# A change to a kernel

A Trainium2 kernel in Tile for eight cores. Each change is traced through the code before it is run; then its result is given, and at the end why.

## The inputs

From the reference program:

~~~python
kernel_name = 'mk_audio_tower_d1_tok_audfeat512_r4_ba0586'
~~~

The reference program's inputs, by name, type and shape, before any split over the cores:

~~~text
x: bfloat16 [16, 8008, 1]
L0_tok_W: bfloat16 [128, 64]
L0_tok_pos_embed: bfloat16 [1, 250, 128]
L0_attn_A: bfloat16 [2, 128, 16]
L0_attn_D_skip: bfloat16 [2, 128]
L0_attn_WB: bfloat16 [2, 128, 16]
L0_attn_bB: bfloat16 [2, 16]
L0_attn_WC: bfloat16 [2, 128, 16]
L0_attn_bC: bfloat16 [2, 16]
L0_attn_Wdt: bfloat16 [2, 128, 128]
L0_attn_bdt: bfloat16 [2, 128]
L0_attn_Wlin: bfloat16 [2, 128, 128]
L0_attn_blin: bfloat16 [2, 128]
L0_attn_Wdec: bfloat16 [128, 128]
L0_attn_bdec: bfloat16 [128]
L0_ffn_Wr: bfloat16 [128, 8]
L0_ffn_br: bfloat16 [8]
L0_ffn_W1: bfloat16 [8, 128, 512]
L0_ffn_b1: bfloat16 [8, 512]
L0_ffn_W2: bfloat16 [8, 512, 128]
L0_ffn_b2: bfloat16 [8, 128]
~~~

## The kernel

This version passes the check below. Parts that the changes do not touch are left out, as marked.

~~~python
from concourse import mybir, bass
from concourse.masks import make_identity
from concourse.mybir import AluOpType as ALU, ActivationFunctionType as ACT
BF = mybir.dt.bfloat16
HF = mybir.dt.float16
F32 = mybir.dt.float32
L = 249
P = 125
LP = 2 * P
D, N, E, FF = 128, 16, 8, 512
NG = 16
XL = 8008
def input_shard_spec():
    return {"x": (("core_a", "core_b", "hbm"), None, None)}
class Plan:
# ... lines 16 to 22 stand in the diff
            self.readers.setdefault(k, []).append(t["n"])
        for k in w:
            t["deps"].update(self.readers.pop(k, ()))
            if k in self.writer:
# ... lines 27 to 85 stand in the diff
    out = outs[0]
    V, S, G, T = nc.vector, nc.scalar, nc.gpsimd, nc.tensor
    x, pos = ins["x"], ins["L0_tok_pos_embed"]
    def dram(t, offset, ap):
        a = t[tuple(slice(None) for _ in t.shape)]
        return bass.AP(a.tensor, offset, ap)
    with tc.sbuf_pool(name="const", bufs=1) as cp, tc.sbuf_pool(name="work", bufs=1) as wp, \
            tc.psum_pool(name="ps", bufs=1) as pp, tc.tile_pool(name="dr", bufs=1, space=bass.MemoryType.DRAM) as dp:
        def ct(shape, dt, name):
            return cp.tile(shape, dt, name=name)
        bufs_of = {"W": 4, "O": 1, "G": 1, "H": 1, "X": 1}
        def bank(shape, tag, name):
            return pp.tile(shape, F32, name=name, tag=tag, bufs=bufs_of[tag])
        S.preload_act_table_set("natural_log_exp_and_others")
# ... lines 100 to 102 left out
        ident = ct([128, 128], BF, "ident")
        make_identity(nc, ident[:])
        wdt = ct([D, 2, D], BF, "wdt")
        wlin = ct([D, 2, D], BF, "wlin")
        wb = ct([D, 2, N], BF, "wb")
        wc = ct([D, 2, N], BF, "wc")
        at = ct([D, 2, N], BF, "at")
        wdec = ct([D, D], BF, "wdec")
        vb = ct([2, 128], BF, "vb")
        vr = ct([8, 128], BF, "vr")
        w1 = ct([D, E, FF], BF, "w1")
        w1z = ct([D, E, FF], BF, "w1z")
        w1p = ct([D, E, FF], HF, "w1p")
        w2 = ct([128, E, 4, D], BF, "w2")
        b2r = ct([E, D], BF, "b2r")
        wr = ct([D, E], BF, "wr")
        wrz = ct([D, E], BF, "wrz")
        wrp = ct([D, E], HF, "wrp")
        bdr = ct([1, D], BF, "bdr")
        Q = nc.sync
# ... lines 123 to 127 left out
        Q.dma_start(out=xr[:, 0, :, :], in_=dram(x, 0, [[32, P], [32 * P, 2], [1, 64]]))
        Q.dma_start(out=post[:], in_=pos[0, :, :].rearrange("(q p) d -> p q d", q=2))
        Q.dma_start(out=wtok[:], in_=ins["L0_tok_W"][:, :])
        Q.dma_start(out=vb[:], in_=ins["L0_attn_bdt"][:, :])
        Q.dma_start(out=at[:], in_=ins["L0_attn_A"].rearrange("i k e -> k i e"))
        Q.dma_start(out=wdt[:], in_=ins["L0_attn_Wdt"].rearrange("i k e -> k i e"))
        Q.dma_start(out=xr[:P - 1, 1, :, :], in_=dram(x, XL, [[32, P - 1], [32 * P, 2], [1, 64]]))
        Q.dma_start(out=wb[:], in_=ins["L0_attn_WB"].rearrange("i k e -> k i e"))
        Q.dma_start(out=xr[P - 1:P, 1, 0, :], in_=dram(x, XL + 32 * (P - 1), [[32, 1], [1, 64]]))
        Q.dma_start(out=wc[:], in_=ins["L0_attn_WC"].rearrange("i k e -> k i e"))
        Q.dma_start(out=vr[4:6, :].rearrange("p (j n) -> p j n", n=N), in_=dram(ins["L0_attn_bB"], 0, [[N, 2], [0, 8], [1, N]]))
        Q.dma_start(out=vr[6:8, :].rearrange("p (j n) -> p j n", n=N), in_=dram(ins["L0_attn_bC"], 0, [[N, 2], [0, 8], [1, N]]))
        Q.dma_start(out=vr[0:2, :], in_=ins["L0_attn_D_skip"][:, :])
        Q.dma_start(out=vr[2:4, :], in_=ins["L0_attn_blin"][:, :])
        def load_up(e):
            W = ins["L0_ffn_W1"]
            Q.dma_start(out=w1[1:, e:e + 2, :], in_=dram(W, e * D * FF + FF, [[FF, D - 1], [D * FF, 2], [1, FF]]))
            Q.dma_start(out=w1z[1:, e:e + 2, :], in_=dram(W, e * D * FF, [[0, D - 1], [D * FF, 2], [1, FF]]))
# ... lines 146 to 162 stand in the diff
        z = ct([128, 248], BF, "z")
        G.memset(z[:], 0.0)
        G.memset(z[:, 120:128], 1.0)
        G.affine_select(out=z[:, 120:128], in_=z[:, 120:128], compare_op=ALU.is_ge, fill=0.0, base=0,
                        pattern=[[-16, 8]], channel_multiplier=1)
        G.affine_select(out=z[:, 120:128], in_=z[:, 120:128], compare_op=ALU.is_ge, fill=0.0, base=15,
                        pattern=[[16, 8]], channel_multiplier=-1)
        NA = 4
        a_t = [ct([128, 4, L], F32, f"a{k}") for k in range(NA)]
        a_l = [ct([128, 8, P], F32, f"al{k}") for k in range(4)]
        for a in a_t + a_l:
            G.memset(a[:, :, 0:1], 0.0)
        yb = [[ct([128, LP], HF, f"yb{i}{b}") for b in range(2)] for i in range(2)]
        rb = [[ct([128, LP], HF, f"rb{i}{b}") for b in range(2)] for i in range(2)]
        xn2 = [ct([P, 2, D], HF, f"xn2{b}") for b in range(2)]
        for i in range(2):
            G.memset(xn2[i][:, :, 0:1], 1.0)
            for b in range(2):
                G.memset(rb[i][b][:, L:], 0.0)
        sela = ct([128, 2, 128, N], BF, "sela")
        wbrep = ct([D, 2, 8, N], BF, "wbrep")
        wcrep = ct([D, 2, 8, N], BF, "wcrep")
        cols = ct([128, 8], F32, "cols")
        bdt = ct([128, 2], F32, "bdt")
        nbdt = ct([128, 2], F32, "nbdt")
        dgd = ct([128, 2, 128], BF, "dgd")
        wf = ct([D, D], HF, "wf")
        brow = ct([1, D], HF, "brow")
        blb = ct([128, 1], BF, "blb")
        wlt = ct([D, D], BF, "wlt")
        wt = ct([64, D], BF, "wt")
        xt = ct([64, 2, 2, P], BF, "xt")
# ... lines 195 to 204 stand in the diff
            return 0.065 + 0.00104 * n
        def vcost(n):
            return 0.07 + 0.00052 * n
        def acost(n, ptr=0):
            return 0.052 + 0.000833 * n + 0.093 * ptr
        def gcost(n):
            return 0.01 + 0.00217 * n
        def psum(key, tag, shape, name):
            R[key] = bank(shape, tag, name)
            return R[key]
        def matmul_px(b):
            px = psum(("px", b), "W", [64, 2, P], "px")
            for q in range(2):
                mm(px[:, q, :], xr[:, b, q, :], ident[:P, :P], q == 0, q == 1)
        def matmul_pw():
            T.matmul(psum("pw", "G", [64, D], "pw")[:], lhsT=wtok[:], rhs=ident[:], start=True, stop=True)
        def tok(h, b, close):
            for q in range(2):
                mm(h[:, q, :], xt[:, b, q, :], wt[:], q == 0, False)
            mm(h.rearrange("p q d -> p (q d)"), ident[:P, :P], post[:].rearrange("p q d -> p (q d)"), False, close)
# ... lines 225 to 247 left out
        def s0_part(k):
            V.tensor_copy(s0[:, 64 * k:64 * k + 64], ident[:, 64 * k:64 * k + 64].unsqueeze(2).to_broadcast([128, 64, N]))
        def sel(i, g):
            V.tensor_tensor(sela[:, i, g * 8:g * 8 + 32], s0[:, g * 8:g * 8 + 32], at[:, i].unsqueeze(1).to_broadcast([128, 32, N]), ALU.mult)
        add("T", 0.12, -10, matmul_pw, w=["pw"], alloc=[("G", "pw")], after=11.4)
        add("S", 0.16, -10, lambda: S.copy(wt[:], R["pw"][:]), r=["pw"], w=["wt"], uses=["pw"])
        for b in range(2):
            k = ("px", b)
            add("T", 0.21, -10 + 3 * b, lambda b=b: matmul_px(b), w=[k], alloc=[("W", k)], after=(11.0, 13.5)[b])
            add("V", 0.33, -10 + 3 * b, lambda b=b: V.tensor_copy(xt[:, b], R["px", b][:]), r=[k], w=[("xt", b)], uses=[k])
            def h1(b=b):
                tok(psum(("h1", b), "HX"[b], [P, 2, D], "h1")[:], b, True)
            add("T", 0.55, -10 + 3 * b, h1, r=[("xt", b), "wt"], w=[("h1", b)], alloc=[("HX"[b], ("h1", b))])
            ln_tasks(f"t{b}", lambda b=b: R["h1", b], (0, 1), xn[b], 0, -9 + 3 * b, ("h1", b), ("h1", b), ("xn", b))
            def py(b=b):
                p = psum(("py", b), "W", [128, 512], "py")
                for q in range(2):
                    mm(p[:, q * P:q * P + P], xn[b][:, q, :], ident[:P, :P], q == 0, q == 1)
            add("T", 0.42, -9 + 3 * b, py, r=[("xn", b)], w=[("py", b)], alloc=[("W", ("py", b))])
            add("S", 0.26, -9 + 3 * b, lambda b=b: S.copy(yb[0][b][:], R["py", b][:, :LP]), r=[("py", b)], w=[("y", 0, b)], uses=[("py", b)])
        for k in range(2):
# ... lines 269 to 277 stand in the diff
        def f():
            V.tensor_copy(bdt[:], R["pvb"][:])
            V.tensor_scalar(nbdt[:], bdt[:], -1.0, 30.0, ALU.mult, ALU.add)
        add("V", 0.26, -9.2, f, r=["pvb"], w=["bdt"], uses=["pvb"])
        def f():
            T.matmul(psum("pv", "O", [128, 8], "pv")[:], lhsT=vr[:], rhs=ident[:8, :8], start=True, stop=True)
        add("T", 0.11, -8, f, w=["pv"], alloc=[("O", "pv")], after=16.3)
        add("V", 0.08, -8, lambda: V.tensor_copy(cols[:], R["pv"][:]), r=["pv"], w=["cols"], uses=["pv"])
        for k, (wsrc, wdst) in enumerate(((wb, wbrep), (wc, wcrep))):
            add("G", 0.34, -9, lambda a=wsrc, c=wdst: G.tensor_copy(c[:], a[:].unsqueeze(2).to_broadcast([D, 2, 8, N])), w=[("wrep", k)], after=14.0 + 0.6 * k)
        for i in range(2):
            add("G", 0.58, (-7, 5)[i], lambda i=i: G.tensor_scalar(dgd[:, i, :], ident[:], cols[:, i:i + 1], None, ALU.mult), r=["cols"], w=[("dgd", i)])
            for g in range(0, 16, 4):
                add("V", 0.34, (-8 if g == 0 else -3) if i == 0 else 3 + g / 4, lambda i=i, g=g: sel(i, g), r=[("s0", g // 8)], w=[("sela", i, g // 4)], after=13.3)
# ... lines 292 to 333 stand in the diff
                    T.matmul(psum(kk, "W", [128, 512], "pbc")[:, :L], lhsT=wrep[:, i].rearrange("k j n -> k (j n)"), rhs=yv, start=True, stop=True)
# ... lines 335 to 388 stand in the diff
                        pu = psum(uk, "W", [128, 512], "pu")
# ... lines 390 to 402 stand in the diff
                    if h == 0:
# ... lines 404 to 414 stand in the diff
                        R["ht", s] = wide("ht", 4, ng, n)
                    z0, z1 = h * q, h * q + q
# ... lines 417 to 423 stand in the diff
                    if x == 0:
                        R["hc", s] = wide("hc", 4, ng, n)
                    {"G": G, "V": V}[eng].tensor_tensor(R["hc", s][:, k:k1, c0:], R["ht", s][:, k:k1, c0:], cb[:, lo:hi].unsqueeze(1).to_broadcast([128, k1 - k, hi - lo]), ALU.mult)
                m = (k1 - k) * (hi - lo)
                dep = [("ht", s, k * parts // ng)] + ([("ht", s, 1)] if k1 > ng // 2 and parts == 2 else [])
                add(eng, gcost(m) if eng == "G" else vcost(m), s, f, r=dep + [("bc", 1, i, b)] + ([("hc", s, 0)] if x else []) * 0, w=[("hc", s, x)], uses=[("htr", s)] + ([("hcr", s)] if x else []), alloc=[("hc", ("hcr", s))] if x == 0 else [])
            for x, (eng, k, k1) in enumerate(cuts):
                def f(k=k, k1=k1, x=x):
                    if s % 4 == 0 and x == 0:
                        psum(("po", i, b), "O", [128, 512], "po")
                        mm(R["po", i, b][:, :L], dgd[:, i, :], yv, True, False)
                    po = R["po", i, b]
                    for c in range(k, k1):
# ... lines 437 to 444 stand in the diff
        def jt(j, shape, name, dt=F32):
            return wp.tile(shape, dt, name=f"{name}_{j[0]}{j[1]}")
        def head_pre(b, pr):
            def f():
                h2 = psum(("h2", b), "HX"[b], [P, 2, D], "h2")
                tok(h2[:], b, False)
                mm(h2[:], ones[:, :P], brow[:].unsqueeze(1).to_broadcast([1, 2, D]), False, False)
            add("T", 0.65, pr, f, r=[("xt", b), "wt", "wf"], w=[("h2", b, 0), ("h2", b, 1)], alloc=[("HX"[b], ("h2", b))])
        def job(j, hp, mp, last):
            b, q0, n = j
            qs = range(q0, q0 + n)
            hk = ("h2", b)
            hq = [("h2", b, q) for q in qs]
            nm = f"{b}{q0}"
            jc = WARM
            def h2s():
                return R[hk][:, q0:q0 + n, :]
# ... lines 462 to 468 stand in the diff
                pq = psum(("pq", nm), "G", [128, 512], "pq")
                for k, q in enumerate(qs):
                    mm(pq[:, k * P:k * P + P], xn2[b][:, q, :], ident[:P, :P], k == 0, k == n - 1)
            add("T", 0.1 * n, hp, f, r=[("xn2", nm)], w=[("pq", nm)], alloc=[("G", ("pq", nm))])
            xm = jt(j, [128, n * P], "xm", HF)
            add("S", acost(n * P), hp, lambda: S.copy(xm[:], R["pq", nm][:, :n * P]), r=[("pq", nm)], w=[("xm", nm)], uses=[("pq", nm)])
            rp = hp + 0.3
            def f():
                pr = psum(("pr", nm), "G", [P, n, E], "pr")
                for k in range(n):
# ... lines 479 to 485 stand in the diff
                    V.max(mx[:, k, :], lg[:, k, :])
            add("V", 0.08 * n, rp, f, r=[("lg", nm)], w=[("mx", nm)])
            def f():
                V.tensor_tensor(ex[:], lg[:], mx[:, :, 0:1].to_broadcast([P, n, E]), ALU.subtract)
                V.tensor_tensor(mk[:], lg[:], mx[:, :, 1:2].to_broadcast([P, n, E]), ALU.is_ge)
            add("V", 0.17, rp, f, r=[("lg", nm), ("mx", nm)], w=[("ex", nm), ("mk", nm)])
            add("S", 0.11, rp, lambda: S.activation(ex[:], ex[:], ACT.Exp), r=[("ex", nm)], w=[("ex", nm)])
            add("V", 0.09, rp, lambda: V.reduce_sum(sm[:], ex[:], axis=mybir.AxisListType.X), r=[("ex", nm)], w=[("sm", nm)])
# ... lines 494 to 514 stand in the diff
                    def f(c=c, pk=pk, w1v=w1v):
                        ph = psum(pk, "W", [128, 512], "ph")
# ... lines 517 to 542 stand in the diff
            mine = jt(j, [P, n, D], "mine", BF)
            every = jt(j, [P, 8, n, D], "every", BF)
            add("S", acost(n * D), mp + 0.9, lambda: S.copy(mine[:], h2s()), r=hq + [("h2j", nm)], w=[("mine", nm)], uses=[hk])
            def f():
                with tc.collective(replica_groups=[list(range(8))], shared_outs=[every[:]], sems=1) as cc:
                    (recv,) = cc.sems
                    cc.remote_dma_broadcast_einops(every[:].rearrange("p r q d -> p r (q d)"), mine[:].rearrange("p q d -> p (q d)"), remote_sem=recv, repeat="R p f -> S p R f")
                    cc.wait_inc(recv, 16, acquire=[every[:]])
                ob = out.rearrange("(r b) l d -> b l r d", b=2)[b]
                for k, q in enumerate(qs):
# ... lines 553 to 581 stand in the diff
~~~

## The check

Each version is built for the chip and then run in the instruction-level simulator with its race detector on. The run must end, and the outputs must be finite and agree with the reference within bounds. A version can fail by a data race, a semaphore race, a deadlock, NaN or inf, wrong values, a read of memory that it has not written, or a refusal by the build. The simulator fills memory that was never written with NaN and refuses most reads of bytes that still belong to an earlier tile. Tile gives a tile its slot at its first write; tiles of one tag take their slots in the order in which the code first writes them, while other ready work may be reordered; a deadlock over slots is found when the kernel is built. The race detector takes semaphore waits and drains, with what follows from them, as order. Queue order serves between TensorE's matmuls and transposes, except in the row-tile case below; on another engine it does not order a compute instruction's write after an earlier compute instruction's read, whatever the distance. It also counts as data races, when nothing orders them, two engines on one PSUM bank and 32-partition quadrant, reads included; two matmuls from different row tiles of one tiling mode into one bank and quadrant; and two Pool instructions in which different Q7 cores both read or both write the same 16 partitions, the cores being counted from each operand's start partition. A wait on an engine's compute instruction covers its earlier compute instructions. Most reads of SBUF or PSUM bytes last written under another tensor's name are refused, padding included.

## Change 1, to the kernel above

~~~diff
--- before.py
+++ after.py
@@ -16,7 +16,8 @@
     def __init__(self, rings):
         self.rings, self.tasks, self.writer, self.readers, self.allocs, self.users = rings, [], {}, {}, {t: [] for t in rings}, {}
     def add(self, eng, cost, prio, fn, r=(), w=(), alloc=(), uses=(), lag=0.0, after=0.0):
-        t = dict(eng=eng, cost=cost, prio=prio, fn=fn, deps=set(), lag=lag, after=after, n=len(self.tasks), ring=[])
+        engs = eng if isinstance(eng, dict) else {eng: cost}
+        t = dict(engs=engs, eng=None, any=isinstance(eng, dict), prio=prio, fn=fn, deps=set(), lag=lag, after=after, n=len(self.tasks), ring=list(alloc))
         for k in r:
             if k in self.writer:
                 t["deps"].add(self.writer[k])
@@ -27,59 +28,67 @@
                 t["deps"].add(self.writer[k])
             self.writer[k] = t["n"]
         t["deps"].discard(t["n"])
-        for tag, key in alloc:
-            a = self.allocs[tag]
-            t["ring"].append((tag, key))
-            a.append(key)
+        for _, key in alloc:
             self.users[key] = [t["n"]]
         for key in uses:
             self.users[key].append(t["n"])
         self.tasks.append(t)
     def run(self):
-        free, start, end, order = {}, {}, {}, []
+        tasks, free, start, end = self.tasks, {}, {}, {}
         taken = {tag: [] for tag in self.rings}
-        todo = list(range(len(self.tasks)))
-        def ready(t):
-            at = max(free.get(t["eng"], 0.0), t["after"])
+        todo = list(range(len(tasks)))
+        def gate(u, eng, raw):
+            o = tasks[u]
+            if o["eng"] == eng:
+                return end[u] + (0.0 if eng == "T" or not raw else 0.12) + o["lag"]
+            return end[u] + 0.2 + o["lag"]
+        def ready(t, eng):
+            at = max(free.get(eng, 0.0), t["after"])
             for d in t["deps"]:
                 if d not in end:
                     return None
-                o = self.tasks[d]
-                same = o["eng"] == t["eng"]
-                at = max(at, end[d] + o["lag"] + ((0.0 if t["eng"] == "T" else 0.12) if same else 0.2))
+                at = max(at, gate(d, eng, True))
             for tag, key in t["ring"]:
                 k = len(taken[tag]) - self.rings[tag]
                 if k >= 0:
                     for u in self.users[taken[tag][k]]:
                         if u not in end:
                             return None
-                        at = max(at, end[u] + (0.0 if self.tasks[u]["eng"] == t["eng"] else 0.2))
+                        at = max(at, gate(u, eng, False))
             return at
         while todo:
+            cands = {}
+            for n in todo:
+                t = tasks[n]
+                if any(d not in end for d in t["deps"]):
+                    continue
+                for eng, cost in t["engs"].items():
+                    at = ready(t, eng)
+                    if at is not None:
+                        cands.setdefault(eng, []).append((at, t["prio"], n, cost))
+            assert cands, [tasks[n]["prio"] for n in todo[:20]]
             best = None
-            first = {}
-            for n in todo:
-                t = self.tasks[n]
-                at = ready(t)
-                if at is None:
-                    continue
-                first.setdefault(t["eng"], []).append((at, t["prio"], n))
-            assert first, [self.tasks[n]["prio"] for n in todo[:20]]
-            for eng, c in first.items():
-                lo = min(a for a, _, _ in c)
-                at, prio, n = min((p, a, n) for a, p, n in c if a <= lo + 0.05)[1], 0, min((p, a, n) for a, p, n in c if a <= lo + 0.05)[2]
-                if best is None or at < best[0]:
-                    best = (at, n)
-            at, n = best
-            t = self.tasks[n]
-            start[n], end[n] = at, at + t["cost"]
-            free[t["eng"]] = end[n]
+            for eng, c in cands.items():
+                lo = min(a for a, *_ in c)
+                pick = min((x for x in c if x[0] <= lo + 0.05), key=lambda x: (x[1], x[0], x[2]))
+                for x in sorted(c, key=lambda x: (x[1], x[0], x[2])):
+                    if x[1] >= pick[1] - 0.2:
+                        break
+                    if x[0] < pick[0] + 0.5 * pick[3]:
+                        pick = x
+                        break
+                if best is None or (pick[0], pick[0] + pick[3]) < best[:2]:
+                    best = (pick[0], pick[0] + pick[3], pick[2], eng)
+            at, fin, n, eng = best
+            t = tasks[n]
+            t["eng"], start[n], end[n] = eng, at, fin
+            free[eng] = fin
             for tag, key in t["ring"]:
                 taken[tag].append(key)
-            order.append(n)
             todo.remove(n)
-        for n in sorted(order, key=lambda n: (start[n], n)):
-            self.tasks[n]["fn"]()
+        for n in range(len(tasks)):
+            t = tasks[n]
+            t["fn"](t["eng"]) if t["any"] else t["fn"]()
         return start, end
 def kernel(tc, ins, outs):
     nc = tc.nc
@@ -146,17 +155,6 @@
         Q.dma_start(out=w1[0:1, :, :], in_=dram(ins["L0_ffn_b1"], 0, [[E * FF, 1], [1, E * FF]]))
         load_up(0)
         load_up(2)
-        Q.dma_start(out=wlin[:], in_=ins["L0_attn_Wlin"].rearrange("i k e -> k i e"))
-        Q.dma_start(out=wdec[:], in_=ins["L0_attn_Wdec"][:, :])
-        Q.dma_start(out=bdr[:], in_=dram(ins["L0_attn_bdec"], 0, [[D, 1], [1, D]]))
-        load_up(4)
-        load_up(6)
-        Q.dma_start(out=wr[1:, :], in_=ins["L0_ffn_Wr"][1:, :])
-        Q.dma_start(out=wr[0:1, :], in_=dram(ins["L0_ffn_br"], 0, [[E, 1], [1, E]]))
-        Q.dma_start(out=wrz[1:, :], in_=dram(ins["L0_ffn_Wr"], 0, [[0, D - 1], [1, E]]))
-        Q.dma_start(out=b2r[:], in_=ins["L0_ffn_b2"][:, :])
-        for e in range(0, E, 2):
-            Q.dma_start(out=w2[:, e:e + 2, :, :], in_=ins["L0_ffn_W2"][e:e + 2].rearrange("e (p c) d -> p e c d", c=4))
         s0 = ct([128, 128, N], BF, "s0")
         ones = ct([1, 128], BF, "ones")
         G.memset(ones[:], 1.0)
@@ -195,10 +193,10 @@
         EN = mybir.EngineType
         uscr = [[dp.tile([8, NG, L], HF, name=f"uscr{i}{b}") for b in range(2)] for i in range(2)]
         R = {}
-        pl_ = Plan({"W": 4, "O": 1, "G": 1, "H": 1, "X": 1, "at": NA, "al": 4, "pro": 2, "ue4": 8, "bt": 3, "ht": 4, "hc": 4,
-                    "te2": 4, "te1": 4})
+        pl_ = Plan({"W": 4, "O": 1, "G": 1, "H": 1, "X": 1, "at": NA, "al": 4, "ue4": 6, "ue8": 4, "bt": 3, "ht": 4, "hc": 4, "te": 6, "hh": 20})
         add = pl_.add
-        COLD, WARM = 0.000835, 0.00044
+        WARMUP = 384
+        COLD, WARM = 0.000835, 0.000525
         def mm(out_, lhsT, rhs, start, stop):
             T.matmul(out_, lhsT=lhsT, rhs=rhs, start=start, stop=stop, skip_group_check=True)
         def pcost(n):
@@ -269,9 +267,24 @@
             add("V", 0.6, -8.5, lambda k=k: s0_part(k), w=[("s0", k)], after=10.6)
         for k in range(4):
             def zero(k=k):
-                V.memset(w1z[0:1, 2 * k:2 * k + 2, :].rearrange("p e f -> p (e f)"), 0.0)
-            add("V", 0.54, -5 if k < 2 else 0.5, zero, w=[("w1z", k)], after=11)
-        add("V", 0.02, -4, lambda: V.memset(wrz[0:1, :], 0.0), w=["wrz"], after=11)
+                G.memset(w1z[0:1, 2 * k:2 * k + 2, :].rearrange("p e f -> p (e f)"), 0.0)
+            add("G", 1.0, -8, zero, w=[("w1z", k)], after=11)
+        add("G", 0.03, -8, lambda: G.memset(wrz[0:1, :], 0.0), w=["wrz"], after=11)
+        def load(cost, prio, fn, after, key):
+            add("Q", cost, prio, fn, w=[key], lag=2.2, after=after)
+        load(0.45, 0.1, lambda: Q.dma_start(out=wlin[:], in_=ins["L0_attn_Wlin"].rearrange("i k e -> k i e")), 20.5, "wlin")
+        load(0.45, 0.2, lambda: Q.dma_start(out=wdec[:], in_=ins["L0_attn_Wdec"][:, :]), 20.5, "wdec")
+        load(0.45, 0.3, lambda: Q.dma_start(out=bdr[:], in_=dram(ins["L0_attn_bdec"], 0, [[D, 1], [1, D]])), 20.5, "bdr")
+        load(1.6, 2.4, lambda: load_up(4), 20.5, ("w1", 4))
+        load(1.6, 2.5, lambda: load_up(6), 20.5, ("w1", 6))
+        def f():
+            Q.dma_start(out=wr[1:, :], in_=ins["L0_ffn_Wr"][1:, :])
+            Q.dma_start(out=wr[0:1, :], in_=dram(ins["L0_ffn_br"], 0, [[E, 1], [1, E]]))
+            Q.dma_start(out=wrz[1:, :], in_=dram(ins["L0_ffn_Wr"], 0, [[0, D - 1], [1, E]]))
+            Q.dma_start(out=b2r[:], in_=ins["L0_ffn_b2"][:, :])
+        load(1.6, 2.6, f, 20.5, "wr")
+        for e in range(0, E, 2):
+            load(0.8, 2.7, lambda e=e: Q.dma_start(out=w2[:, e:e + 2, :, :], in_=ins["L0_ffn_W2"][e:e + 2].rearrange("e (p c) d -> p e c d", c=4)), 20.5, ("w2", e))
         def f():
             T.matmul(psum("pvb", "O", [128, 2], "pvb")[:], lhsT=vb[:], rhs=ident[:2, :2], start=True, stop=True)
         add("T", 0.11, -9.5, f, w=["pvb"], alloc=[("O", "pvb")], after=12.6)
@@ -292,42 +305,44 @@
         add("V", 0.07, 3, lambda: V.tensor_copy(blb[:], cols[:, 3:4]), r=["cols"], w=["blb"])
         def f():
             T.matmul(psum("pwl", "G", [D, D], "pwl")[:], lhsT=wlin[:, 1, :], rhs=ident[:], start=True, stop=True)
-        add("T", 0.11, 3, f, w=["pwl"], alloc=[("G", "pwl")], after=26)
+        add("T", 0.11, 3, f, r=["wlin"], w=["pwl"], alloc=[("G", "pwl")])
         add("S", 0.16, 3, lambda: S.copy(wlt[:], R["pwl"][:]), r=["pwl"], w=["wlt"], uses=["pwl"])
         def f():
             p = psum("pwf", "H", [D, 2, D], "pwf")
             mm(p[:, 0, :], wlt[:], wdec[:], True, True)
             mm(p[0:1, 1, :], blb[:], wdec[:], False, False)
             mm(p[0:1, 1, :], ones[:, :1], bdr[:], False, True)
-        add("T", 0.33, 3.1, f, r=["wlt", "blb"], w=["pwf"], alloc=[("H", "pwf")])
+        add("T", 0.33, 3.1, f, r=["wlt", "blb", "wdec", "bdr"], w=["pwf"], alloc=[("H", "pwf")])
         def f():
             S.copy(wf[:], R["pwf"][:, 0, :])
             S.copy(brow[:], R["pwf"][0:1, 1, :])
         add("S", 0.32, 3.1, f, r=["pwf"], w=["wf"], uses=["pwf"])
-        add("G", 0.16, 8.5, lambda: G.tensor_tensor(wrp[:], wr[:], wrz[:], ALU.subtract), r=["wrz"], w=["wrp"], after=40)
+        add("G", 0.16, 8.5, lambda: G.tensor_tensor(wrp[:], wr[:], wrz[:], ALU.subtract), r=["wrz", "wr"], w=["wrp"])
         for e in range(E):
-            add("G", 1.11, -6 if e < 4 else 2 * e - 4, lambda e=e: G.tensor_tensor(w1p[:, e, :], w1[:, e, :], w1z[:, e, :], ALU.subtract),
-                r=[("w1z", e // 2)], w=[("w1p", e)], after=19.5 if e < 4 else 30)
+            add("G", 1.11, -6 if e < 4 else e - 1.5, lambda e=e: G.tensor_tensor(w1p[:, e, :], w1[:, e, :], w1z[:, e, :], ALU.subtract),
+                r=[("w1z", e // 2), ("w1", e // 2 * 2)], w=[("w1p", e)], after=18.5 if e < 4 else 26)
         def prologue(i, b, pr):
             y = yb[i][b]
             yk = ("y", i, b)
             if i == 1:
                 def f():
                     T.matmul(psum(("pl", b), "G", [128, 512], "pl")[:, :LP], lhsT=wlin[:, 0, :], rhs=rb[0][b][:], start=True, stop=True)
-                add("T", 0.21, pr, f, r=[("rb", 0, b)], w=[("pl", b)], alloc=[("G", ("pl", b))])
+                add("T", 0.21, pr, f, r=[("rb", 0, b), "wlin"], w=[("pl", b)], alloc=[("G", ("pl", b))])
                 add("S", 0.35, pr, lambda: S.activation(y[:], R["pl", b][:, :LP], ACT.Identity, bias=cols[:, 2:3]), r=[("pl", b), "cols"], w=[yk], uses=[("pl", b)])
             yv = y[:, 0:L]
             k = ("pd", i, b)
             def f():
                 T.matmul(psum(k, "G", [128, 512], "pd")[:, :L], lhsT=wdt[:, i, :], rhs=yv, start=True, stop=True)
             add("T", 0.21, pr, f, r=[yk], w=[k], alloc=[("G", k)])
-            t = {n: wp.tile([128, L], d, name=f"{n}{b}" if d is F32 else f"{n}{i}{b}", tag=f"{n}{b}" if d is F32 else f"{n}{i}{b}") for n, d in (("rr", F32), ("ee", F32), ("ll", F32), ("dt", HF), ("u", HF), ("bb", HF), ("cb", HF))}
+            t = {n: wp.tile([128, L], d, name=f"{n}{i}{b}") for n, d in (("rr", F32), ("ee", F32), ("ll", F32), ("dt", HF), ("u", HF), ("bb", HF), ("cb", HF))}
             R["pro", i, b] = t
             add("S", 0.35, pr, lambda: S.activation(t["rr"][:], R[k][:, :L], ACT.Relu, bias=nbdt[:, i:i + 1], scale=-1.0), r=[k, "bdt"], w=[("rr", i, b)], uses=[k])
             add("S", 0.39, pr, lambda: S.activation(t["ee"][:], t["rr"][:], ACT.Exp, bias=c30[:, 0:1], scale=-1.0), r=[("rr", i, b)], w=[("ee", i, b)])
             add("S", 0.3, pr, lambda: S.activation(t["ll"][:], t["ee"][:], ACT.Ln, bias=1.0), r=[("ee", i, b)], w=[("ll", i, b)])
-            add("V", 0.39, pr, lambda: V.scalar_tensor_tensor(t["dt"][:], R[k][:, :L], bdt[:, i:i + 1], t["ll"][:], ALU.add, ALU.max), r=[k, ("ll", i, b)], w=[("dt", i, b)], uses=[k])
-            add("V", 0.2, pr, lambda: V.tensor_tensor(t["u"][:], t["dt"][:], yv, ALU.mult), r=[("dt", i, b), yk], w=[("u", i, b)])
+            def f():
+                V.scalar_tensor_tensor(t["dt"][:], R[k][:, :L], bdt[:, i:i + 1], t["ll"][:], ALU.add, ALU.max)
+                V.tensor_tensor(t["u"][:], t["dt"][:], yv, ALU.mult)
+            add("V", 0.71, pr, f, r=[k, ("ll", i, b), yk, "bdt"], w=[("dt", i, b), ("u", i, b)], uses=[k])
             for n, (wrep, dst, c) in enumerate(((wbrep, t["bb"], 4), (wcrep, t["cb"], 6))):
                 kk = ("pbc", n, i, b)
                 def f(wrep=wrep, kk=kk):
@@ -335,54 +350,53 @@
                 add("T", 0.21, pr + (0.3, 1)[n], f, r=[yk, ("wrep", n)], w=[kk], alloc=[("W", kk)])
                 add("S", 0.35, pr + (0.3, 1)[n], lambda dst=dst, c=c, kk=kk: S.activation(dst[:], R[kk][:, :L], ACT.Identity, bias=cols[:, c + i:c + i + 1]), r=[kk, "cols"], w=[("bc", n, i, b)], uses=[kk])
             src = uscr[i][b][:]
-            ng = 8 if (i, b) == (1, 1) else 4
-            first = {(0, 0): 3, (0, 1): 1, (1, 0): 1, (1, 1): 0}[i, b]
-            add("Q", 0.05, pr, lambda: Q.dma_start(out=src.rearrange("j g l -> g j l"), in_=t["u"][:]), r=[("u", i, b)], w=[("uscr", i, b)], lag=2.0)
-            for s in range(first, NG // ng):
+            ng = 8 if i else 4
+            add("Q", 0.05, pr, lambda: Q.dma_start(out=src.rearrange("j g l -> g j l"), in_=t["u"][:]), r=[("u", i, b)], w=[("uscr", i, b)], lag=3.3)
+            for s in range(2 if (i, b) == (0, 0) else 0, NG // ng):
                 key = ("ue", i, b, s)
                 tag = f"ue{ng}"
-                def f(s=s, key=key):
-                    R[key] = wp.tile([128, ng, L], HF, name=f"ue{ng}", tag=f"ue{ng}", bufs=(2 if ng == 8 else 8))
+                def f(s=s, key=key, tag=tag):
+                    R[key] = wp.tile([128, ng, L], HF, name=tag, tag=tag, bufs=4 if ng == 8 else 6)
                     Q.dma_start(out=R[key][:].rearrange("p g l -> p (g l)"), in_=bass.AP(src.tensor, src.offset + s * ng * L, [[NG * L, 8], [0, N], [1, ng * L]]))
-                add("Q", 0.45, pr, f, r=[("uscr", i, b)], w=[key], alloc=[("ue4", key)] if ng == 4 else [], lag=2.3 if ng == 4 else 3.2)
+                add("Q", 0.78 * ng / 4, pr, f, r=[("uscr", i, b)], w=[key], alloc=[(tag, key)], lag=2.1)
         def wide(tag, bufs, ng, n):
             return wp.tile([128, 8 * P], HF, name=tag, tag=tag, bufs=bufs)[:, :ng * n].rearrange("p (g c) -> p g c", g=ng)
         def step(s):
-            late = s >= 12
-            i, b, g0 = (s // 8, (s // 4) % 2, (s % 4) * 4) if not late else (1, 1, (s % 2) * 8)
+            late = s >= 8
+            i, b = s // 8, (s // 4) % 2
+            g0 = (s % 2) * 8 if late else (s % 4) * 4
             t = R["pro", i, b]
             dt, u, bb, cb, yv = t["dt"], t["u"], t["bb"], t["cb"], yb[i][b][:, 0:L]
             w = 4 if late else 2
             ng = 2 * w
-            second = s >= 14
+            second = late and s % 4 >= 2
             lo = P if second else 0
             hi = (L if second else P) if late else L
             n = P if late else L
             c0 = 1 if second else 0
             m0 = n - 1
-            a = a_l[s - 12] if late else a_t[s % NA]
-            parts = {0: 2, 13: 2, 15: 2}.get(s, 1)
-            if late:
-                src = {12: None, 13: ("ue", 1, 1, 1), 14: ("ue", 1, 1, 0), 15: ("ue", 1, 1, 1)}[s]
-            else:
-                src = ("ue", i, b, s % 4) if s in (3, 5, 6, 7, 9, 10, 11) else None
-            byd = src is not None
-            if not byd:
-                src = ("ue", "pe", s)
-            ring = [("ue4", src)] if not late else []
+            a = a_l[s % 4] if late else a_t[s % NA]
+            parts = 2 if s in (0, 15) else 1
+            byd = s > 1
+            src = ("ue", i, b, s % 2 if late else s % 4) if byd else ("ue", "pe", s)
+            ring = [] if byd else [("ue4", src)]
+            ringa = ("al" if late else "at", ("at", s))
+            pec = COLD if s < 2 else WARM
             for h in range(2):
                 k = h * w
                 pk = ("pa", s, h)
                 def f(k=k, pk=pk):
                     pa = psum(pk, "W", [128, 512], "pa")
+                    if 2 <= s < 10:
+                        mm(pa[:, :WARMUP], ident[:], s0[:].rearrange("d c n -> d (c n)")[:, :WARMUP], True, True)
                     for m in range(w):
                         g = g0 + k + m
                         mm(pa[:, m * m0:m * m0 + m0], sela[:, i, g * 8:g * 8 + 8, :].rearrange("d j n -> d (j n)"), dt[:, lo + 1 - c0:hi], m == 0, m == w - 1)
-                add("T", w * m0 * COLD, s - 2.2, f, r=[("dt", i, b)] + [("sela", i, (g0 + k) // 4)], w=[pk], alloc=[("W", pk)])
+                add("T", (w * m0 + (WARMUP if 2 <= s < 10 else 0)) * pec, s - 2.2, f, r=[("dt", i, b)] + [("sela", i, (g0 + k) // 4)], w=[pk], alloc=[("W", pk)])
                 def f(k=k, pk=pk):
                     S.activation(a[:, k:k + w, 1:], R[pk][:, :w * m0].rearrange("p (g l) -> p g l", g=w), ACT.Exp)
-                add("S", acost(w * m0), s - 2.2, f, r=[pk], w=[("a", s, h)], uses=[pk] + ([("at", s)] if h and not late else []),
-                    alloc=[("at", ("at", s))] if h == 0 and not late else [])
+                add("S", acost(w * m0), s - 2.2, f, r=[pk], w=[("a", s, h)], uses=[pk] + ([("at", s)] if h else []),
+                    alloc=[ringa] if h == 0 else [])
                 if not byd:
                     uk = ("pu", s, h)
                     def f(k=k, uk=uk):
@@ -390,13 +404,12 @@
                         for m in range(w):
                             g = g0 + k + m
                             mm(pu[:, m * n:m * n + n], s0[:, g * 8:g * 8 + 8, :].rearrange("d j n -> d (j n)"), u[:, :n], m == 0, m == w - 1)
-                    add("T", w * n * COLD, s - 2.1, f, r=[("u", i, b), ("s0", (g0 + k) // 8)], w=[uk], alloc=[("W", uk)])
+                    add("T", w * n * pec, s - 2.1, f, r=[("u", i, b), ("s0", (g0 + k) // 8)], w=[uk], alloc=[("W", uk)])
                     def f(k=k, uk=uk, h=h):
                         if h == 0:
-                            tg = "ueL" if late else "ue4"
-                            R[src] = wp.tile([128, ng, n], HF, name=tg, tag=tg, bufs=1 if late else 8)
+                            R[src] = wp.tile([128, ng, n], HF, name="ue4", tag="ue4", bufs=6)
                         S.copy(R[src][:, k:k + w, :], R[uk][:, :w * n].rearrange("p (g l) -> p g l", g=w))
-                    add("S", acost(w * n), s - 2.1, f, r=[uk] + ([("uep", s, 0)] if h else []), w=[("uep", s, h)], uses=[uk] + ([src] if h and not late else []), alloc=ring if h == 0 else [])
+                    add("S", acost(w * n), s - 2.1, f, r=[uk] + ([("uep", s, 0)] if h else []), w=[("uep", s, h)], uses=[uk] + ([src] if h else []), alloc=ring if h == 0 else [])
             q = ng // parts
             for h in range(parts):
                 def f(h=h):
@@ -404,11 +417,11 @@
                         R["bt", s] = wide("bt", 3, ng, n)
                     V.tensor_tensor(R["bt", s][:, h * q:h * q + q, c0:], R[src][:, h * q:h * q + q, lo:hi], bb[:, lo:hi].unsqueeze(1).to_broadcast([128, q, hi - lo]), ALU.mult)
                 dep = [src] if byd else ([("uep", s, h)] if parts == 2 else [("uep", s, 0), ("uep", s, 1)])
-                add("V", vcost(q * (hi - lo)), s - 1.05, f, r=dep + [("bc", 0, i, b)], w=[("bt", s, h)], uses=([src] if not late else []) + ([("btr", s)] if h else []), alloc=[("bt", ("btr", s))] if h == 0 else [])
+                add("V", vcost(q * (hi - lo)), s - 1.05, f, r=dep + [("bc", 0, i, b)], w=[("bt", s, h)], uses=[src] + ([("btr", s)] if h else []), alloc=[("bt", ("btr", s))] if h == 0 else [])
                 if second:
                     def f(h=h):
                         V.tensor_copy(R["bt", s][:, h * q:h * q + q, 0], R["ht", s - 2][:, h * q:h * q + q, P - 1])
-                    add("V", 0.075, s - 0.55, f, r=[("bt", s, h)] + [("ht", s - 2, x) for x in range(2)], w=[("bt", s, h)], uses=[("btr", s), ("htr", s - 2)])
+                    add("V", 0.075, s - 0.55, f, r=[("bt", s, h)] + [("ht", s - 2, 0)], w=[("bt", s, h)], uses=[("btr", s), ("htr", s - 2)])
             for h in range(parts):
                 def f(h=h):
                     if h == 0:
@@ -417,7 +430,7 @@
                     V.tensor_tensor_scan(R["ht", s][:, z0:z1].rearrange("p g c -> p (g c)"), a[:, z0:z1].rearrange("p g l -> p (g l)"),
                                          R["bt", s][:, z0:z1].rearrange("p g c -> p (g c)"), 0.0, ALU.mult, ALU.add)
                 add("V", 0.049 + 0.002083 * q * n, s, f, r=([("a", s, h)] if parts == 2 else [("a", s, 0), ("a", s, 1)]) + [("bt", s, h), ("ord", s - 1)], w=[("ht", s, h), ("ord", s)],
-                    uses=([("at", s)] if not late else []) + [("btr", s)] + ([("htr", s)] if h else []), alloc=[("ht", ("htr", s))] if h == 0 else [])
+                    uses=[("at", s), ("btr", s)] + ([("htr", s)] if h else []), alloc=[("ht", ("htr", s))] if h == 0 else [])
             cuts = [("G", 0, w), ("G", w, ng)] if s != 15 else [("G", 0, 3), ("V", 3, 8)]
             for x, (eng, k, k1) in enumerate(cuts):
                 def f(eng=eng, k=k, k1=k1, x=x):
@@ -437,8 +450,8 @@
                         g = g0 + c
                         mm(po[:, lo:hi], z[:, 120 - 8 * g:248 - 8 * g], R["hc", s][:, c, c0:], False, g == NG - 1)
                 fi = s % 4 == 0 and x == 0
-                add("T", ((k1 - k) * (hi - lo) + (L if fi else 0)) * COLD, s + 0.3, f, r=[("hc", s, x), ("dgd", i)], w=[("po", i, b, second)], uses=[("hcr", s)] + ([] if fi else [("po", i, b)]), alloc=[("O", ("po", i, b))] if fi else [])
-            if s in (3, 7, 11, 13, 15):
+                add("T", ((k1 - k) * (hi - lo) + (L if fi else 0)) * pec, s + 0.3, f, r=[("hc", s, x), ("dgd", i)], w=[("po", i, b, second)], uses=[("hcr", s)] + ([] if fi else [("po", i, b)]), alloc=[("O", ("po", i, b))] if fi else [])
+            if s in (3, 7) or late and s % 2:
                 def f():
                     S.activation(rb[i][b][:, lo:hi], R["po", i, b][:, lo:hi], ACT.Relu)
                 add("S", acost(hi - lo), s + 0.3, f, r=[("po", i, b, second)], w=[("rb", i, b, second) if late else ("rb", i, b)], uses=[("po", i, b)])
@@ -462,7 +475,7 @@
             def f():
                 for q in qs:
                     mm(R[hk][:, q, :], rb[1][b][:, q * P:q * P + P], wf[:], False, True)
-            add("T", 0.1 * n, hp, f, r=["wf", ("rb", 1, b, bool(q0)) if b else ("rb", 1, b)], w=hq, uses=[hk])
+            add("T", 0.1 * n, hp, f, r=["wf", ("rb", 1, b, bool(q0))], w=hq, uses=[hk])
             add("T", 0, hp, lambda: None, r=hq, w=[("h2j", nm)])
             ln_tasks("m" + nm, lambda: R[hk], list(qs), xn2[b], 1, hp, ("h2j", nm), hk, ("xn2", nm))
             def f():
@@ -479,7 +492,8 @@
                     mm(pr[:, k, :], xm[:, k * P:k * P + P], wrp[:], k == 0, k == n - 1)
             add("T", 0.1, rp, f, r=[("xm", nm), "wrp"], w=[("pr", nm)], alloc=[("G", ("pr", nm))])
             lg, mx, ex, mk = jt(j, [P, n, E], "lg"), jt(j, [P, n, 8], "mx"), jt(j, [P, n, E], "ex"), jt(j, [P, n, E], "mk")
-            sm, cw = jt(j, [P, n], "sm"), jt(j, [P, n, E], "cw", HF)
+            sm, cw = jt(j, [P, n], "sm"), jt(j, [P, n, E], "cw")
+            cwh = jt(j, [P, n, E], "cwh", HF)
             add("V", 0.08, rp, lambda: V.tensor_copy(lg[:], R["pr", nm][:]), r=[("pr", nm)], w=[("lg", nm)], uses=[("pr", nm)])
             def f():
                 for k in range(n):
@@ -494,21 +508,21 @@
             add("G", 0.13, rp, lambda: G.tensor_tensor(mk[:], mk[:], ex[:], ALU.mult), r=[("ex", nm), ("mk", nm)], w=[("mk", nm)])
             add("V", 0.08, rp, lambda: V.reciprocal(sm[:], sm[:]), r=[("sm", nm)], w=[("sm", nm)])
             add("G", 0.13, rp, lambda: G.tensor_tensor(cw[:], mk[:], sm[:].unsqueeze(2).to_broadcast([P, n, E]), ALU.mult), r=[("mk", nm), ("sm", nm)], w=[("cw", nm)])
+            add("G", 0.05, rp + 0.1, lambda: G.tensor_copy(cwh[:], cw[:]), r=[("cw", nm)], w=[("cwh", nm)])
             cwt = jt(j, [E, n, P], "cwt", HF)
             def f():
                 pc = psum(("pc", nm), "G", [E, n, P], "pc")
                 for k in range(n):
-                    mm(pc[:, k, :], cw[:, k, :], ident[:P, :P], k == 0, k == n - 1)
-            add("T", 0.12, rp + 0.5, f, r=[("cw", nm)], w=[("pc", nm)], alloc=[("G", ("pc", nm))])
+                    mm(pc[:, k, :], cwh[:, k, :], ident[:P, :P], k == 0, k == n - 1)
+            add("T", 0.12, rp + 0.5, f, r=[("cwh", nm)], w=[("pc", nm)], alloc=[("G", ("pc", nm))])
             add("S", acost(n * P), rp + 0.5, lambda: S.copy(cwt[:], R["pc", nm][:]), r=[("pc", nm)], w=[("cwt", nm)], uses=[("pc", nm)])
             def f():
                 for k, q in enumerate(qs):
                     mm(R[hk][:, q, :], cwt[:, k, :], b2r[:], False, True)
-            add("T", 0.1 * n, mp + 0.35, f, r=[("cwt", nm)] + hq, w=hq + [("h2j", nm)], uses=[hk])
+            add("T", 0.1 * n, mp + 0.35, f, r=[("cwt", nm), "wr"] + hq, w=hq + [("h2j", nm)], uses=[hk])
             w = 4 // n
             for e in range(E):
-                hh = wp.tile([128, 4, n * P], HF, name="hh", tag=f"hh{n}", bufs=8 * (3 - n))
-                R["hh", j, e] = hh
+                hk_ = ("hh", nm, e)
                 w1v = w1p[:, e, :].rearrange("d (p c) -> d c p", c=4)
                 for x, c in enumerate(range(0, 4, w)):
                     pk = ("ph", nm, e, x)
@@ -517,26 +531,31 @@
                         for m in range(w):
                             mm(ph[:, m * n * P:(m + 1) * n * P], w1v[:, c + m, :], xm[:], m == 0, m == w - 1)
                     add("T", 500 * jc, mp + 0.1 * e, f, r=[("xm", nm), ("w1p", e)], w=[pk], alloc=[("W", pk)])
-                    eng = relu_engine(j, e, x)
-                    def f(c=c, pk=pk, hh=hh, eng=eng):
-                        dst = hh[:, c:c + w, :].rearrange("f c t -> f (c t)")
+                    def f(eng, e=e, pk=pk):
+                        hh = wp.tile([128, 4, P], HF, name="hh", tag="hh", bufs=20)
+                        R["hh", j, e] = hh
+                        dst = hh[:].rearrange("f c t -> f (c t)")
                         if eng == "V":
                             V.tensor_scalar(dst, R[pk][:, :4 * P], 0.0, None, ALU.max)
                         else:
                             S.activation(dst, R[pk][:, :4 * P], ACT.Relu)
-                    add(eng, 0.468 if eng == "S" else 0.585, mp + 0.1 * e, f, r=[pk], w=[("hh", nm, e, x)], uses=[pk])
+                    add({"S": 0.468, "V": 0.585}, 0, mp + 0.1 * e, f, r=[pk], w=[hk_], uses=[pk], alloc=[("hh", hk_)])
                 pk = ("pe", nm, e)
-                def f(e=e, pk=pk, hh=hh):
+                def f(e=e, pk=pk):
+                    hh = R["hh", j, e]
                     pe = psum(pk, "W", [P, n, D], "pe")
                     for c in range(4):
                         for k in range(n):
                             mm(pe[:, k, :], hh[:, c, k * P:k * P + P], w2[:, e, c, :], c == 0 and k == 0, c == 3 and k == n - 1)
-                add("T", n * 4 * 0.056, mp + 0.1 * e + 0.25, f, r=[("hh", nm, e, x) for x in range(n)], w=[pk], alloc=[("W", pk)])
-                def f(e=e, pk=pk):
-                    te = wp.tile([P, n, D], HF, name="te", tag=f"te{n}", bufs=4)
+                add("T", n * 4 * 0.056, mp + 0.1 * e + 0.25, f, r=[hk_, ("w2", e // 2 * 2)], w=[pk], alloc=[("W", pk)], uses=[hk_])
+                def f(eng, e=e, pk=pk):
+                    te = wp.tile([P, n, D], HF, name="te", tag="te", bufs=6)
                     R["te", j, e] = te
-                    V.tensor_tensor(te[:], R[pk][:], cw[:, :, e:e + 1].to_broadcast([P, n, D]), ALU.mult)
-                add("V", pcost(n * D), mp + 0.1 * e + 0.25, f, r=[pk, ("cw", nm)], w=[("te", nm, e)], uses=[pk], alloc=[(f"te{n}", ("te", nm, e))])
+                    if eng == "V":
+                        V.tensor_tensor(te[:], R[pk][:], cw[:, :, e:e + 1].to_broadcast([P, n, D]), ALU.mult)
+                    else:
+                        S.activation(te[:, 0, :], R[pk][:, 0, :], ACT.Identity, scale=cw[:, 0, e:e + 1])
+                add({"V": pcost(n * D), "S": 0.26}, 0, mp + 0.1 * e + 0.25, f, r=[pk, ("cw", nm)], w=[("te", nm, e)], uses=[pk], alloc=[("te", ("te", nm, e))])
                 def f(e=e):
                     mm(h2s(), ident[:P, :P], R["te", j, e][:], False, True)
                 add("T", n * 0.056, mp + 0.1 * e + 0.4, f, r=[("te", nm, e)], w=hq + [("h2j", nm)], uses=[hk, ("te", nm, e)])
@@ -553,29 +572,27 @@
                     m = P - q
                     (Q if k == 0 or not last else S).dma_start(out=ob[q * P:q * P + m], in_=every[:m, :, k, :])
             add("G", 3.0, mp + 0.9, f, r=[("mine", nm)], w=[("out", nm)])
-        J0, J1, J2 = (0, 0, 2), (1, 0, 1), (1, 1, 1)
-        def relu_engine(j, e, x):
-            if j == J0:
-                return "V" if e >= 6 and x else "S"
-            return "V" if e % 3 == 2 else "S"
         prologue(0, 0, -7)
-        prologue(0, 1, 0)
+        prologue(0, 1, -2.5)
         for s in range(0, 4):
             step(s)
         prologue(1, 0, 4)
         for s in range(4, 8):
             step(s)
         prologue(1, 1, 8)
-        for s in range(8, 12):
+        for s in range(8, 10):
             step(s)
-        head_pre(0, 11.5)
-        job(J0, 12.5, 20, False)
+        head_pre(0, 9.5)
+        job((0, 0, 1), 10.3, 20, False)
+        for s in range(10, 12):
+            step(s)
+        job((0, 1, 1), 12.3, 21, False)
         for s in range(12, 14):
             step(s)
         head_pre(1, 13)
-        job(J1, 14.5, 21, False)
+        job((1, 0, 1), 14.3, 22, False)
         for s in range(14, 16):
             step(s)
-        job(J2, 16, 22, True)
+        job((1, 1, 1), 16, 23, True)
         with tc.manual_schedule(engines={EN.PE, EN.DVE, EN.Activation, EN.Pool}):
             pl_.run()
~~~

### Trace

1. Hunks in order.
- Plan.add: each task now holds a dict of candidate engines, and `ring=list(alloc)`.
- Plan.run: a new list scheduler chooses engine and time. The last loop no longer sorts by start and now walks `for n in range(len(tasks))`.
- Loads: wlin, wdec, bdr, w1[4..7], wr, b2r and w2 move into "Q" tasks.
- Rings: `"ue4": 6, "ue8": 4`, "te" 6, "hh" 20. WARMUP is added.
- Zeroing of w1z and wrz moves from V to G.
- Weight tasks get extra read keys.
- prologue: per-(i,b) tile names, dt and u merged into one task, ue tiles of 4 or 8 groups, tag `ue4` with bufs=6.
- step: late from s>=8, a_l[s % 4], only s=0,1 expand u on PE, warm-up matmul into pa.
- job: cw in F32, cwh in HF, hh and te allocated inside tasks, engine chosen by the plan.
- Main list: four single-q jobs, with a new order of steps and jobs.

2. Moved loads: does each reader still have a traced writer in front of it? wlin is read by `pwl` and by `prologue(1, b)`, and both tasks are added after the load tasks. w2 is loaded before any job, and wr, wrz and b2r before `wrp` and the head. The emission loop goes by n, so each load is traced before its readers. The zeroing writes row 0 of w1z while load_up writes `w1z[1:, ...]`, so the bytes are disjoint. Closed by n order.

3. WARMUP: `mm(pa[:, :WARMUP], ident[:], s0[...][:, :WARMUP], True, True)` is 384 fp32 columns, 1536 of 2048 bytes in one bank. The next matmul has start at m == 0, which clears the bank's bits, and later m write disjoint columns (2*248 = 496 late or early 4*124 = 496). The Trainium skill's PSUM page says a start matmul clears bits over the whole bank and quadrants written, then overwrites. The warm-up values do not survive in columns 0..495, and only `:w * m0` is read. s0 is BF, ident BF. This one holds.

4. Operands of the job: `S.activation(te[:, 0, :], R[pk][:, 0, :], ACT.Identity, scale=cw[:, 0, e:e + 1])` has an F32 [P,1] scale, which the ScalarE page allows as a pointer operand. n is 1 in all four jobs, so te[:, 0, :] is the whole tile. `cwh` is written by G from cw and read by the matmul with ident BF. hh is [128, 4, 125], w = 4, so x has only the value 0 and one task writes the whole tile. Legal.

5. Second-half carry: for s = 10, 11, 14, 15 the column-0 copy reads ("ht", s-2). s = 8, 9, 12, 13 have parts 1, so key ("ht", s-2, 0) exists. a_l[s % 4] is reused by s = 12..15 after s = 8..11; the scans of 8..11 are traced before the writes of 12..15, so Tile orders them. Nothing found here.

6. The emission order. Before, functions were called by `sorted(order, key=lambda n: (start[n], n))`. Now they are called by n. The planner respects ring limits only in its own chosen order (`taken[tag].append(key)`), while Tile hands out slots in the order of first writes in the code. Do the tags survive n order?

7. PSUM tags. G (1 slot): pw, pvb is O; each of pwl, pd, pl, pq, pr, pc is allocated and its readers follow before the next allocation. O: pvb, pv, then po(0,0) over steps 0..3, closed by the relu at s = 3 before step 4 writes po(0,1). po(1,0) covers 8..11 with job (0,0,1) traced between, and that job uses W, G and H only. H: h1, pwf, then h2 of b = 0 lasting over the two b = 0 jobs, and b = 1 uses X. W: each pa, pu, pbc, ph, pe is read within the next tasks, fewer than four open. No block there.

8. SBUF tag ue4. The n order in the main list is `prologue(0, 0, -7)`, `prologue(0, 1, -2.5)`, then steps 0..3. In prologue, ng = 4 for i = 0, and the loop is `range(2 if (i, b) == (0, 0) else 0, NG // ng)`:
- (0,0): s = 2, 3, tiles 1 and 2.
- (0,1): s = 0, 1, 2, 3, tiles 3, 4, 5, 6.
Each does `R[key] = wp.tile([128, ng, L], HF, name=tag, tag=tag, bufs=4 if ng == 8 else 6)` and writes it by DMA. All six slots are now given out.

9. Step 0 has byd = (s > 1) = False, so it does `R[src] = wp.tile([128, ng, n], HF, name="ue4", tag="ue4", bufs=6)` and S.copy writes it. This is the seventh tile of the tag, and step 1 brings an eighth. The seventh needs some tile of 1..6 to be released. Who reads those? Only the bt multiply `V.tensor_tensor(R["bt", s]..., R[src]...)` of step 2 (tile 1), step 3 (tile 2), and steps 4..7 (tiles 3..6).

10. Could Tile let step 2's bt multiply go first and break the cycle? That multiply is the first write of bt tile 2. Tag bt has `wide("bt", 3, ng, n)`, and tiles of a tag are first written in code order: bt of step 0, step 1, step 2. The bt of step 0 multiplies R[("ue","pe",0)], the seventh ue4 tile, which has no slot. So: tile 7 waits for the release of tile 1 or a later one, that waits for bt 2 or later, that waits for bt 0, and bt 0 waits for tile 7. Reordering other ready work does not open it, and if manual_schedule keeps V in traced order the cycle is only tighter.

11. Would the old count have helped? The passing code had bufs=8 for ue4, and emission by planned start put the step 0 and 1 expansions ahead of the late loads. Here bufs is 6 and the six loads come first in the code. The planner's own ring check may well accept, since in its clock the loads wait for `lag=3.3` after the scratch store while the pe copies start sooner; but that order is not what is emitted. It does not bear on the slots.

12. Remaining tags: ue8 has 4 slots: prologue(1,0) gives 2, prologue(1,1) 2, total 4, no excess. te and hh are written and consumed in each e, within 6 and 20. ht and hc, 4 each, are consumed by step s or s+2. These pass in n order.

13. Weighing: the slot cycle on ue4 is certain on every schedule and is met while the kernel is built, before any value or race can be observed. Nothing else traced gave a fault. The forecast is a deadlock found at build, with step 0's expansion waiting for an ue4 slot held by tiles that steps 2 to 7 read.

Verdict before the run: it deadlocks (chance of passing: 4 in 100).

### Result

The version deadlocked.

~~~text
concourse.bass_interp.DeadlockException: Deadlock detected!
Tile ue4_462 (needed by I-463, InstTensorCopy from kernel.py::411) is waiting for a slot of tag 'ue4' (without tag= or offset=, a tile's tag is its name) of pool 'work' (bufs=6); all of that tag's slots are held by ue4_429, ue4_431, ue4_447, ue4_449, ue4_451, ue4_453.
If the tiles on a line above must be live at the same time, raise bufs= for their tag or give some of them another tag.
Core 0, ins I-467, InstActivation from kernel.py::397 deadlocked waiting for instruction I-463, InstTensorCopy from kernel.py::411 to start in instruction I-467
Core 0, ins I-471, InstTensorCopy from kernel.py::411 deadlocked waiting for instruction I-467, InstActivation from kernel.py::397 to start in instruction I-471
Core 0, ins I-473, InstTensorTensor from kernel.py::418 deadlocked waiting for instruction I-463, InstTensorCopy from kernel.py::411 to complete in instruction I-473
Core 0, ins I-474, InstTensorTensor from kernel.py::418 deadlocked waiting for instruction I-471, InstTensorCopy from kernel.py::411 to complete in instruction I-474
Core 0, ins I-474, InstTensorTensor from kernel.py::418 deadlocked waiting for instruction I-473, InstTensorTensor from kernel.py::418 to start in instruction I-474
Core 0, ins I-476, InstTensorScalarPtr from kernel.py::430 deadlocked waiting for instruction I-473, InstTensorTensor from kernel.py::418 to complete in instruction I-476
Core 0, ins I-476, InstTensorScalarPtr from kernel.py::430 deadlocked waiting for instruction I-474, InstTensorTensor from kernel.py::418 to start in instruction I-476
Core 0, ins I-477, InstTensorScalarPtr from kernel.py::430 deadlocked waiting for instruction I-467, InstActivation from kernel.py::397 to complete in instruction I-477
Core 0, ins I-477, InstTensorScalarPtr from kernels/kernel.p
~~~

## Trying a fix

Steps 8 to 10 found it. Ue4_462, needed by I-463, is step 0's tile; the six holders, ue4_429 to ue4_453, are the prologue loads for steps 2 to 7. Step 6's `for n in range(len(tasks))` set it off; emission can instead follow the order `taken` was checked in.

~~~diff
--- before.py
+++ after.py
@@ -87,5 +87,5 @@
                 taken[tag].append(key)
             todo.remove(n)
-        for n in range(len(tasks)):
+        for n in end:
             t = tasks[n]
             t["fn"](t["eng"]) if t["any"] else t["fn"]()
~~~

`end` gains its keys in the order of the picks. A pick has its dependencies in `end` and, when it allocates, every user of the tile whose slot it takes, so first writes follow the checked rings. The risk is a dependency that carries no key and that task order supplied, such as second-half writes into po or the fixed `a_l` buffers, or a wrong value that the deadlock hid. The added keys make this look modest. Chance of passing: 82 in 100.

The patched version gave wrong values.

~~~text
AssertionError: relative error 4.265100e-02 > 2e-2
assert 0.042651001653752345 < 0.02
~~~

### A second try, on top of the first

The first fault is gone: the build passes and values appear, so pick order suits the rings. The message gives only a relative error, 0.0427 against 0.02. Likely cause: `a` is the fixed buffer `a_l[s % 4]` or `a_t[s % NA]`, and only the h == 0 Exp carries `alloc=[ringa]`. While that one waits for the scan of s - 4, the h == 1 Exp has no ring and keys `("a", s, h)` that differ. It can be picked first and overwrite groups w to 2w before that scan reads them; Tile then keeps the wrong traced order. Task order hid this. The change also brings `a_l` reuse, s = 12 after 8. Keys named by buffer supply the missing order for both halves. The second parts of bt and hc also lack a tie to their allocating first parts.

~~~diff
--- before.py
+++ after.py
@@ -396,5 +396,5 @@
                 def f(k=k, pk=pk):
                     S.activation(a[:, k:k + w, 1:], R[pk][:, :w * m0].rearrange("p (g l) -> p g l", g=w), ACT.Exp)
-                add("S", acost(w * m0), s - 2.2, f, r=[pk], w=[("a", s, h)], uses=[pk] + ([("at", s)] if h else []),
+                add("S", acost(w * m0), s - 2.2, f, r=[pk], w=[("a", late, s % 4, h)], uses=[pk] + ([("at", s)] if h else []),
                     alloc=[ringa] if h == 0 else [])
                 if not byd:
@@ -418,5 +418,5 @@
                     V.tensor_tensor(R["bt", s][:, h * q:h * q + q, c0:], R[src][:, h * q:h * q + q, lo:hi], bb[:, lo:hi].unsqueeze(1).to_broadcast([128, q, hi - lo]), ALU.mult)
                 dep = [src] if byd else ([("uep", s, h)] if parts == 2 else [("uep", s, 0), ("uep", s, 1)])
-                add("V", vcost(q * (hi - lo)), s - 1.05, f, r=dep + [("bc", 0, i, b)], w=[("bt", s, h)], uses=[src] + ([("btr", s)] if h else []), alloc=[("bt", ("btr", s))] if h == 0 else [])
+                add("V", vcost(q * (hi - lo)), s - 1.05, f, r=dep + [("bc", 0, i, b)] + ([("bt", s, 0)] if h else []), w=[("bt", s, h)], uses=[src] + ([("btr", s)] if h else []), alloc=[("bt", ("btr", s))] if h == 0 else [])
                 if second:
                     def f(h=h):
@@ -430,5 +430,5 @@
                     V.tensor_tensor_scan(R["ht", s][:, z0:z1].rearrange("p g c -> p (g c)"), a[:, z0:z1].rearrange("p g l -> p (g l)"),
                                          R["bt", s][:, z0:z1].rearrange("p g c -> p (g c)"), 0.0, ALU.mult, ALU.add)
-                add("V", 0.049 + 0.002083 * q * n, s, f, r=([("a", s, h)] if parts == 2 else [("a", s, 0), ("a", s, 1)]) + [("bt", s, h), ("ord", s - 1)], w=[("ht", s, h), ("ord", s)],
+                add("V", 0.049 + 0.002083 * q * n, s, f, r=([("a", late, s % 4, h)] if parts == 2 else [("a", late, s % 4, 0), ("a", late, s % 4, 1)]) + [("bt", s, h), ("ord", s - 1)], w=[("ht", s, h), ("ord", s)],
                     uses=[("at", s), ("btr", s)] + ([("htr", s)] if h else []), alloc=[("ht", ("htr", s))] if h == 0 else [])
             cuts = [("G", 0, w), ("G", w, ng)] if s != 15 else [("G", 0, 3), ("V", 3, 8)]
@@ -440,5 +440,5 @@
                 m = (k1 - k) * (hi - lo)
                 dep = [("ht", s, k * parts // ng)] + ([("ht", s, 1)] if k1 > ng // 2 and parts == 2 else [])
-                add(eng, gcost(m) if eng == "G" else vcost(m), s, f, r=dep + [("bc", 1, i, b)] + ([("hc", s, 0)] if x else []) * 0, w=[("hc", s, x)], uses=[("htr", s)] + ([("hcr", s)] if x else []), alloc=[("hc", ("hcr", s))] if x == 0 else [])
+                add(eng, gcost(m) if eng == "G" else vcost(m), s, f, r=dep + [("bc", 1, i, b)] + ([("hc", s, 0)] if x else []), w=[("hc", s, x)], uses=[("htr", s)] + ([("hcr", s)] if x else []), alloc=[("hc", ("hcr", s))] if x == 0 else [])
             for x, (eng, k, k1) in enumerate(cuts):
                 def f(k=k, k1=k1, x=x):
~~~

Each Exp now waits for the scan that last read its buffer half, since the scans are readers of the same key, so no pick can put s = 12 to 15 before s = 8 to 11. Up to four pa tiles may hold the W banks for longer, yet the awaited scans need no further W tile. The message names no buffer, so another unkeyed order or a top-2 routing flip could be the true cause. Chance of passing: 72 in 100.

The patched version passed the check.

The deadlock was gone after the first try, and the whole patch passes in the simulator; it was not run on a chip. Which hunk of the second try cured the values is unproven, since all four ran together. The `bt` and `hc` ties can have changed them only by shifting the planner's picks: a second part emitted before its first would have looked up `R["bt", s]` or `R["hc", s]` before it was set, and the first patch would have stopped with a KeyError. The try's "the awaited scans need no further W tile" is too broad: a scan reads `bt`, which needs `pbc` and, for s = 0 and 1, `pu`, and both are W tiles. The passing run shows only that the planner found an order. "Task order hid this" was never seen: the only version in task order stopped at build. The `hc` tie adds order at s = 15 in the planner alone: its clock now places the `V` part after the `G` part. A planner key moves where a call is emitted and is not itself a wait between the engines.

## Why change 1 failed

The rule is that slots go out in the order in which the code makes first writes, so emission has to be an order in which the slots suffice. The order in which `taken` counted them is one such order. It comes from the check's statement on tiles of one tag. Before the change `ue4` had `bufs=8`, four i = 0 loads instead of six, and emission sorted by `start`.

The second failure has a rule of its own, read from the code. Tile protects a fixed buffer according to the traced order, so a planner that emits in pick order needs a key, a ring or another dependency that orders every access of each reuse. A ring on the first half does not hold back the second. Before the change each late step had its own `a_l[s - 12]`; `a_t` was already reused by s % NA with a ring on its first half only. The passing run fits this account, but the missing order was not isolated.

On a chip. The build stops while the instructions are being ordered, so no program exists and nothing reaches a chip.

The trace in hindsight. Steps 8 to 10 decided the deadlock.

Step 3 swaps its labels in "2*248 = 496 late or early 4*124 = 496": early steps have w = 2 and m0 = 248, late steps w = 4 and m0 = 124. The product is 496 either way, so its closing stands.

Step 5 holds for added order only. In pick order nothing keyed tied the second-half Exp of s = 12 to 15 to the scans of s = 8 to 11, so its "Nothing found here" does not carry over to the first patch.

Step 11 rests on a guess, as the planner's start times are not printed. The patched version shows that some pick order fits 6 slots. The tags cleared in steps 7 and 12 were not run in added order beyond the stop.

To carry over. When a change alters the order in which a planner's tasks are emitted, count each tag's first writes in the emitted order against its `bufs`, and see whether the tile that finds no slot feeds a reader that must precede the release of the tiles holding them. Then check that every reuse of a fixed buffer is ordered by a key, a ring or another dependency, for each part of the buffer.
